# A change to a kernel

A Trainium2 kernel in Tile for eight cores. Each change is traced through the code before it is run; then its result is given, and at the end why.

## The inputs

From the reference program:

~~~python
kernel_name = 'mk_seq_preln_d1_jaxref_r4_0dbe1c'
_drawn_inputs = setup_float32
def setup_float32(seed: int=0):
    np.random.seed(seed)
    _w = jnp.asarray
    def _L0_attn_setup():
        import jax, jax.numpy as jnp
        import numpy as np
        import math
        D_MODEL = 256
        NUM_HEADS = 16
        HEAD = D_MODEL // NUM_HEADS
        EPS = 1e-05
        def _layernorm(x, w, b):
            mean = jnp.mean(x, axis=-1, keepdims=True)
            var = jnp.var(x, axis=-1, keepdims=True)
            return (x - mean) * w / jnp.sqrt(var + EPS) + b
        key = jax.random.key(0)
        ks = jax.random.split(key, 5)
        x = jax.random.normal(ks[0], (2, 512, D_MODEL), dtype=jnp.float32)
        wq = jax.random.uniform(ks[1], (NUM_HEADS, D_MODEL, HEAD), dtype=jnp.float32) * 0.02
        wk = jax.random.uniform(ks[2], (NUM_HEADS, D_MODEL, HEAD), dtype=jnp.float32) * 0.02
        wv = jax.random.uniform(ks[3], (NUM_HEADS, D_MODEL, HEAD), dtype=jnp.float32) * 0.02
        wo = jax.random.uniform(ks[4], (D_MODEL, D_MODEL), dtype=jnp.float32) * 0.02
        ln_w = jnp.ones((D_MODEL,), dtype=jnp.float32)
        ln_b = jnp.zeros((D_MODEL,), dtype=jnp.float32)
        return {'x': x, 'ln_w': ln_w, 'ln_b': ln_b, 'wq': wq, 'wk': wk, 'wv': wv, 'wo': wo}
    _L0_attn_in = _L0_attn_setup()
    def _L0_ffn_setup():
        import jax, jax.numpy as jnp
        import numpy as np
        B, T, E, C, H, G = (2, 512, 8, 256, 512, 16)
        key = jax.random.key(0)
        ks = jax.random.split(key, 7)
        return {'hidden_states': jax.random.normal(ks[0], (B, T, C), jnp.float32), 'w_red': jax.random.normal(ks[1], (C, G), jnp.float32) * 0.02, 'wg': jax.random.normal(ks[2], (E, G), jnp.float32), 'W1': jax.random.normal(ks[3], (E, C, H), jnp.float32) * 0.02, 'b1': jax.random.normal(ks[4], (E, H), jnp.float32) * 0.02, 'W2': jax.random.normal(ks[5], (E, H, C), jnp.float32) * 0.02, 'b2': jax.random.normal(ks[6], (E, C), jnp.float32) * 0.02}
    _L0_ffn_in = _L0_ffn_setup()
    _d = {'L0_attn_x': _L0_attn_in['x'], 'L0_attn_ln_w': _L0_attn_in['ln_w'], 'L0_attn_ln_b': _L0_attn_in['ln_b'], 'L0_attn_wq': _L0_attn_in['wq'], 'L0_attn_wk': _L0_attn_in['wk'], 'L0_attn_wv': _L0_attn_in['wv'], 'L0_attn_wo': _L0_attn_in['wo'], 'L0_ffn_w_red': _L0_ffn_in['w_red'], 'L0_ffn_wg': _L0_ffn_in['wg'], 'L0_ffn_W1': _L0_ffn_in['W1'], 'L0_ffn_b1': _L0_ffn_in['b1'], 'L0_ffn_W2': _L0_ffn_in['W2'], 'L0_ffn_b2': _L0_ffn_in['b2']}
    _x0 = _d['L0_attn_x']
    _d['L0_attn_x'] = jax.random.normal(jax.random.fold_in(jax.random.key(0), 1), (8, 1024, 256), dtype=_x0.dtype)
    del _x0
    return _d
def setup_float32(seed=0):
    import zlib
    import numpy as np
    out = dict(_drawn_inputs(seed))
    spreads = {'L0_attn_ln_w': (1.0, 0.6), 'L0_attn_ln_b': (0.0, 0.404)}
    factors = {'L0_attn_wq': 8.0,
     'L0_attn_wk': 8.0,
     'L0_attn_wv': 8.0,
     'L0_attn_wo': 8.0,
     'L0_ffn_w_red': 7.83,
     'L0_ffn_wg': 7.818,
     'L0_ffn_W1': 7.767,
     'L0_ffn_b1': 64.0,
     'L0_ffn_W2': 7.547,
     'L0_ffn_b2': 200.0}
    for name, (base, spread) in spreads.items():
        noise = np.random.default_rng([zlib.crc32(name.encode()), seed]).standard_normal(out[name].shape)
        drawn = base * np.exp(spread * noise) if base else spread * noise
        out[name] = jnp.asarray(drawn.astype(out[name].dtype))
    for name, factor in factors.items():
        out[name] = (out[name] * factor).astype(out[name].dtype)
    return out
def setup_inputs():
    return {k: jnp.asarray(v).astype(jnp.bfloat16) for k, v in setup_float32(0).items()}
~~~

## The kernel

This version passes the check below. Lines that stand in the diff are not repeated here, as marked.

~~~python
import ml_dtypes
import numpy as np
from concourse import mybir
# ... lines 4 to 26 stand in the diff
    x = ins["L0_attn_x"]
    out = outs[0]
    ctab = nc.inline_tensor(_consts(), name="ctab")
    with (
        tc.sbuf_pool(name="const", bufs=1) as cp,
        tc.sbuf_pool(name="work", bufs=2) as wp,
        tc.sbuf_pool(name="prob", bufs=6) as pp,
# ... lines 34 to 389 stand in the diff
~~~

## The check

Each version is built for the chip and then run in the instruction-level simulator with its race detector on. The run must end, and the outputs must be finite and agree with the reference within bounds. A version can fail by a data race, a semaphore race, a deadlock, NaN or inf, wrong values, a read of memory that it has not written, or a refusal by the build. The simulator fills memory that was never written with NaN and refuses most reads of bytes that still belong to an earlier tile. Tile gives a tile its slot at its first write; tiles of one tag take their slots in the order in which the code first writes them, while other ready work may be reordered; a deadlock over slots is found when the kernel is built. The race detector takes semaphore waits and drains, with what follows from them, as order. Queue order serves between TensorE's matmuls and transposes, except in the row-tile case below; on another engine it does not order a compute instruction's write after an earlier compute instruction's read, whatever the distance. It also counts as data races, when nothing orders them, two engines on one PSUM bank and 32-partition quadrant, reads included; two matmuls from different row tiles of one tiling mode into one bank and quadrant; and two Pool instructions in which different Q7 cores both read or both write the same 16 partitions, the cores being counted from each operand's start partition. A wait on an engine's compute instruction covers its earlier compute instructions. Most reads of SBUF or PSUM bytes last written under another tensor's name are refused, padding included.

## Change 1, to the kernel above

~~~diff
--- before.py
+++ after.py
@@ -4,23 +4,29 @@
 F32 = mybir.dt.float32
 BF = mybir.dt.bfloat16
 U32 = mybir.dt.uint32
+I32 = mybir.dt.int32
 U16 = mybir.dt.uint16
 ACT = mybir.ActivationFunctionType
 ALU = mybir.AluOpType
 AX = mybir.AxisListType
+ENG = mybir.EngineType
 NT = 8
 SHIFT = 55.0
-BATCHES = [[0, 1], [2, 3], [4, 5], [6], [7]]
-GROUPS = [[0, 1, 2, 3], [4, 5, 6], [7]]
+GROUPS = [[0, 1, 2, 3, 4], [5, 6, 7]]
+SENDS = [[0, 1, 2, 3, 4], [5, 6], [7]]
+MAGIC = float(0x5F3759DF)
 def input_shard_spec():
     return {"L0_attn_x": (("core_a", "core_b", "hbm"), None, None)}
 def _consts():
-    c = np.zeros((128, 416), np.float32)
+    c = np.zeros((128, 418), np.float32)
     c[:, 0:128] = np.eye(128)
     c[:, 160:192] = 8.0
+    c[:, 224:256] = 8.0
     for t in range(128):
         c[t, 256 + (127 - t) // 4] = 16.0 ** ((127 - t) % 4)
     c[0, 288:416] = 1.0
+    for p in range(128):
+        c[p, 416 + (p // 16) % 2] = 0.25
     return c.astype(ml_dtypes.bfloat16)
 def kernel(tc, ins, outs):
     nc = tc.nc
@@ -34,356 +40,426 @@
         tc.psum_pool(name="ps_s", bufs=3) as pss,
         tc.psum_pool(name="ps_a", bufs=1) as psa,
         tc.psum_pool(name="ps_m", bufs=1) as psm,
+        tc.manual_schedule(engines={ENG.PE, ENG.Activation, ENG.SP}),
     ):
+        nc.scalar.preload_act_table_set("exp_and_others")
         x_sb = cp.tile([128, NT, 256], BF, name="x_sb")
         xr = x[0].rearrange("(i p) c -> p i c", p=128)
-        nc.sync.dma_start(out=x_sb[:, 0:4, :], in_=xr[:, 0:4, :])
-        ct = cp.tile([128, 416], BF, name="ct")
-        nc.scalar.dma_start(out=ct[:], in_=ctab[:, :])
-        ident, base8, cst, e1 = ct[:, 0:128], ct[:, 128:256], ct[:, 256:288], ct[:, 288:416]
+        ct = cp.tile([128, 418], BF, name="ct")
         lnw = cp.tile([128, 2], BF, name="lnw")
         lnb = cp.tile([128, 2], BF, name="lnb")
-        nc.sync.dma_start(out=lnw[:], in_=ins["L0_attn_ln_w"].rearrange("(k c) -> c k", c=128))
-        nc.scalar.dma_start(out=lnb[:], in_=ins["L0_attn_ln_b"].rearrange("(k c) -> c k", c=128))
-        wqp = cp.tile([128, 2, 16, 32], BF, name="wqp")
-        wkp = cp.tile([128, 2, 16, 32], BF, name="wkp")
+        wq = cp.tile([128, 2, 16, 16], BF, name="wq")
+        wk = cp.tile([128, 2, 16, 16], BF, name="wk")
         wv = cp.tile([128, 2, 16, 16], BF, name="wv")
-        nc.vector.memset(wqp[:], 0.0)
-        nc.vector.memset(wkp[:], 0.0)
-        for kc in range(2):
-            sl = slice(kc * 128, kc * 128 + 128)
-            nc.scalar.dma_start(out=wqp[:, kc, :, 0:16], in_=ins["L0_attn_wq"][:, sl, :].rearrange("h c e -> c h e"))
-            nc.sync.dma_start(out=wkp[:, kc, :, 0:16], in_=ins["L0_attn_wk"][:, sl, :].rearrange("h c e -> c h e"))
-        nc.sync.dma_start(out=x_sb[:, 4:8, :], in_=xr[:, 4:8, :])
-        for kc in range(2):
-            sl = slice(kc * 128, kc * 128 + 128)
-            nc.scalar.dma_start(out=wv[:, kc, :, :], in_=ins["L0_attn_wv"][:, sl, :].rearrange("h c e -> c h e"))
         wo = cp.tile([128, 2, 256], BF, name="wo")
-        nc.sync.dma_start(out=wo[:], in_=ins["L0_attn_wo"].rearrange("(k c) d -> c k d", c=128))
         wred = cp.tile([128, 2, 16], BF, name="wred")
-        nc.sync.dma_start(out=wred[:], in_=ins["L0_ffn_w_red"].rearrange("(k c) g -> c k g", c=128))
         wg = cp.tile([8, 16], BF, name="wg")
-        nc.sync.dma_start(out=wg[:], in_=ins["L0_ffn_wg"][:, :])
         w1s = cp.tile([128, 4, 4, 512], BF, name="w1s")
         w2s = cp.tile([128, 8, 4, 256], BF, name="w2s")
         b1s = cp.tile([128, 4, 512], BF, name="b1s")
         b2s = cp.tile([128, 4, 256], BF, name="b2s")
+        ident, base8, cst, e1 = ct[:, 0:128], ct[:, 128:256], ct[:, 256:288], ct[:, 288:416]
+        def load_heads(dst, src, kc):
+            nc.sync.dma_start(out=dst[:, kc], in_=src[:, kc * 128:kc * 128 + 128, :].rearrange("h c e -> c h e"))
+        nc.sync.dma_start(out=x_sb[:, 0:1, :], in_=xr[:, 0:1, :])
+        nc.sync.dma_start(out=ct[:], in_=ctab[:, :])
+        load_heads(wk, ins["L0_attn_wk"], 0)
+        nc.sync.dma_start(out=lnw[:], in_=ins["L0_attn_ln_w"].rearrange("(k c) -> c k", c=128))
+        nc.sync.dma_start(out=lnb[:], in_=ins["L0_attn_ln_b"].rearrange("(k c) -> c k", c=128))
+        load_heads(wk, ins["L0_attn_wk"], 1)
+        load_heads(wq, ins["L0_attn_wq"], 0)
+        load_heads(wq, ins["L0_attn_wq"], 1)
+        nc.sync.dma_start(out=x_sb[:, 1:4, :], in_=xr[:, 1:4, :])
+        load_heads(wv, ins["L0_attn_wv"], 0)
+        load_heads(wv, ins["L0_attn_wv"], 1)
+        nc.sync.dma_start(out=x_sb[:, 4:8, :], in_=xr[:, 4:8, :])
+        nc.sync.dma_start(out=wo[:], in_=ins["L0_attn_wo"].rearrange("(k c) d -> c k d", c=128))
+        nc.sync.dma_start(out=wred[:], in_=ins["L0_ffn_w_red"].rearrange("(k c) g -> c k g", c=128))
+        nc.sync.dma_start(out=wg[:], in_=ins["L0_ffn_wg"][:, :])
         nc.gpsimd.memset(b1s[:], 0.0)
-        nc.gpsimd.memset(b2s[:], 0.0)
+        for g in range(2):
+            nc.sync.dma_start(out=b1s[32 * g:32 * g + 1], in_=ins["L0_ffn_b1"][4 * g:4 * g + 4, :].unsqueeze(0))
         for g in range(4):
             ps = slice(32 * g, 32 * g + 32)
             e0, kk = 4 * (g % 2), g // 2
             for s in range(4):
                 r0 = 64 * s + 32 * kk
                 nc.sync.dma_start(out=w1s[ps, s], in_=ins["L0_ffn_W1"][e0:e0 + 4, r0:r0 + 32, :].rearrange("e q n -> q e n"))
+        nc.gpsimd.memset(b2s[:], 0.0)
+        for g in range(2):
+            nc.sync.dma_start(out=b2s[32 * g:32 * g + 1], in_=ins["L0_ffn_b2"][4 * g:4 * g + 4, :].unsqueeze(0))
         for g in range(4):
             ps = slice(32 * g, 32 * g + 32)
             e0, kk = 4 * (g % 2), g // 2
             for s in range(8):
                 r0 = 64 * s + 32 * kk
                 nc.sync.dma_start(out=w2s[ps, s], in_=ins["L0_ffn_W2"][e0:e0 + 4, r0:r0 + 32, :].rearrange("e q n -> q e n"))
-        for g in range(2):
-            nc.sync.dma_start(out=b1s[32 * g:32 * g + 1], in_=ins["L0_ffn_b1"][4 * g:4 * g + 4, :].unsqueeze(0))
-            nc.sync.dma_start(out=b2s[32 * g:32 * g + 1], in_=ins["L0_ffn_b2"][4 * g:4 * g + 4, :].unsqueeze(0))
         zeros = cp.tile([128, 272], BF, name="zeros")
         nc.vector.memset(zeros[:], 0.0)
-        eps = cp.tile([128, 1], F32, name="eps")
-        nc.vector.memset(eps[:], 1e-5)
-        nc.scalar.preload_act_table_set("natural_log_exp_and_others")
+        va = cp.tile([128, NT, 16, 17], BF, name="va")
+        nc.gpsimd.memset(va[:, :, :, 16:17], 1.0)
+        zT = [[cp.tile([128, 2, 128], BF, name=f"zT{a}{b}") for b in range(2)] for a in range(2)]
+        gT = [[cp.tile([128, 4, 128], BF, name=f"gT{a}{b}") for b in range(2)] for a in range(2)]
+        for a in range(2):
+            for b in range(2):
+                o = slice(64 - 64 * b, 128 - 64 * b)
+                nc.gpsimd.memset(zT[a][b][o], 0.0)
+                nc.gpsimd.memset(gT[a][b][o], 0.0)
         st = cp.tile([128, NT, 6], F32, name="st")
         mv = cp.tile([128, NT, 2], F32, name="mv")
-        r1 = cp.tile([128, NT], F32, name="r1")
-        r12 = cp.tile([128, NT], F32, name="r12")
-        v2 = cp.tile([128, NT], F32, name="v2")
+        ab = cp.tile([128, 2, NT], F32, name="ab")
+        rr = cp.tile([128, 2, NT], F32, name="rr")
+        r1p = cp.tile([128, NT], F32, name="r1p")
+        m1 = cp.tile([128, NT], F32, name="m1")
         xn = cp.tile([128, NT, 256], BF, name="xn")
         yT = cp.tile([128, 2, NT * 128], BF, name="yT")
         qT = cp.tile([128, 4, NT * 128], BF, name="qT")
-        kT = cp.tile([128, 4, NT * 128], BF, name="kT")
-        va = cp.tile([128, NT, 16, 17], BF, name="va")
-        nc.gpsimd.memset(va[:, :, :, 16:17], 1.0)
+        kT = cp.tile([128, 2, NT * 128], BF, name="kT")
         lnwf = cp.tile([128, 2], F32, name="lnwf")
         lnbf = cp.tile([128, 2], F32, name="lnbf")
-        identf = cp.tile([128, 128], F32, name="identf")
-        def ln_half(hf):
-            ts = slice(4 * hf, 4 * hf + 4)
-            for i in range(4 * hf, 4 * hf + 4):
-                nc.vector.bn_stats(st[:, i, :], x_sb[:, i, :])
-            for i in range(4 * hf, 4 * hf + 4):
-                nc.vector.bn_aggr(mv[:, i, :], st[:, i, :])
-            var = mv[:, ts, 1]
-            nc.scalar.activation(r1[:, ts], var, ACT.Ln, bias=eps[:])
-            nc.scalar.activation(r1[:, ts], r1[:, ts], ACT.Exp, scale=-0.5)
-            nc.vector.tensor_mul(v2[:, ts], var, r1[:, ts])
-            nc.vector.tensor_mul(v2[:, ts], v2[:, ts], r1[:, ts])
-            nc.scalar.activation(r12[:, ts], v2[:, ts], ACT.Ln, bias=eps[:])
-            nc.scalar.activation(r12[:, ts], r12[:, ts], ACT.Exp, scale=-0.5)
-            nc.vector.tensor_mul(r12[:, ts], r12[:, ts], r1[:, ts])
-            for i in range(4 * hf, 4 * hf + 4):
-                nc.vector.tensor_scalar(xn[:, i, :], x_sb[:, i, :], mv[:, i, 0:1], r12[:, i:i + 1], ALU.subtract, ALU.mult)
-        def proj_half(hf, first):
-            for kc in range(2):
-                tp = (pss if first else psm).tile([128, 512], BF, name="tp", tag="s" if first else "misc")
-                for i in range(4):
-                    nc.tensor.transpose(tp[:, i * 128:(i + 1) * 128], xn[:, 4 * hf + i, kc * 128:(kc + 1) * 128], ident)
-                nc.vector.tensor_scalar(yT[:, kc, hf * 512:(hf + 1) * 512], tp[:], lnwf[:, kc:kc + 1], lnbf[:, kc:kc + 1], ALU.mult, ALU.add)
-                yield
-            cs = slice(hf * 512, hf * 512 + 512)
-            for j in range(4):
-                for a, w in ((0, wqp), (1, wkp)):
-                    if first:
-                        p = pss.tile([128, 512], F32, name="pj", tag="s")
-                    else:
-                        p = psm.tile([128, 512], F32, name="pj", tag="misc")
-                    for kc in range(2):
-                        nc.tensor.matmul(p[:], w[:, kc, 4 * j:4 * j + 4, :].rearrange("p a b -> p (a b)"), yT[:, kc, cs], start=kc == 0, stop=kc == 1)
-                    if a == 1:
-                        nc.vector.tensor_copy(kT[:, j, cs], p[:])
-                    elif first:
-                        nc.scalar.activation(qT[:, j, cs], p[:], ACT.Copy, scale=0.25)
-                    else:
-                        nc.vector.tensor_scalar_mul(qT[:, j, cs], p[:], 0.25)
-                    yield
-            for i2 in range(2):
-                if first:
-                    p = pss.tile([128, 2, 256], F32, name="pv", tag="s")
-                else:
-                    p = psm.tile([128, 2, 256], F32, name="pv", tag="misc")
-                for ii in range(2):
-                    i = 4 * hf + 2 * i2 + ii
-                    for kc in range(2):
-                        nc.tensor.matmul(p[:, ii, :], yT[:, kc, i * 128:(i + 1) * 128], wv[:, kc].rearrange("p a b -> p (a b)"), start=kc == 0, stop=kc == 1)
-                i = 4 * hf + 2 * i2
-                nc.vector.tensor_copy(va[:, i:i + 2, :, 0:16], p[:].rearrange("p a (h e) -> p a h e", h=16))
-                yield
+        msk = cp.tile([128, 2], F32, name="msk")
         ghl = cp.tile([128, 2, 16], BF, name="ghl")
-        def gate_weights():
-            nc.gpsimd.tensor_copy(identf[:], ident)
-            wgf = cp.tile([8, 16], F32, name="wgf")
-            wgsq = cp.tile([8, 16], F32, name="wgsq")
-            nc.vector.tensor_copy(wgf[:], wg[:])
-            nc.vector.tensor_mul(wgsq[:], wgf[:], wgf[:])
-            ss = cp.tile([8, 1], F32, name="ss")
-            nc.vector.reduce_sum(ss[:], wgsq[:], axis=AX.X)
-            nc.vector.tensor_scalar_max(ss[:], ss[:], 1e-8)
-            rn = cp.tile([8, 1], F32, name="rn")
-            nc.scalar.activation(rn[:], ss[:], ACT.Ln)
-            nc.scalar.activation(rn[:], rn[:], ACT.Exp, scale=-0.5)
-            wgn = cp.tile([8, 16], F32, name="wgn")
-            nc.vector.tensor_scalar_mul(wgn[:], wgf[:], rn[:])
-            wredf = cp.tile([128, 2, 16], F32, name="wredf")
-            nc.vector.tensor_copy(wredf[:], wred[:])
-            yield
-            gps = psm.tile([128, 512], F32, name="gps", tag="misc")
-            nc.tensor.transpose(gps[0:16, 0:8], wgn[:], identf[0:8, 0:8])
-            for kc in range(2):
-                nc.tensor.transpose(gps[0:16, 128 + kc * 128:256 + kc * 128], wredf[:, kc, :], identf[:])
-            gT = cp.tile([16, 384], F32, name="gT")
-            nc.vector.tensor_copy(gT[:, 0:8], gps[0:16, 0:8])
-            nc.vector.tensor_copy(gT[:, 128:384], gps[0:16, 128:384])
-            yield
-            gp2 = psm.tile([128, 512], F32, name="gp2", tag="misc")
-            for kc in range(2):
-                nc.tensor.matmul(gp2[:, kc * 8:kc * 8 + 8], gT[:, 128 + kc * 128:256 + kc * 128], gT[:, 0:8], start=True, stop=True)
-            gp2v = gp2[:, 0:16].rearrange("p (k e) -> p k e", k=2)
-            nc.vector.tensor_copy(ghl[:, :, 0:8], gp2v)
-            nc.vector.tensor_sub(ghl[:, :, 8:16], gp2v, ghl[:, :, 0:8])
-            yield
-        zT = [cp.tile([128, 2, 4, 128], BF, name=f"zT{a}") for a in range(2)]
-        gTt = [cp.tile([128, 8, 128], BF, name=f"gTt{a}") for a in range(2)]
-        for a in range(2):
-            nc.gpsimd.memset(zT[a][64:128], 0.0)
-            nc.gpsimd.memset(gTt[a][64:128], 0.0)
         tags = cp.tile([128, NT, 32], U16, name="tags")
+        l8 = cp.tile([128, NT, 8], F32, name="l8")
         score = cp.tile([128, NT], F32, name="score")
         x1 = cp.tile([128, NT, 256], F32, name="x1")
         at = cp.tile([128, NT, 256], BF, name="at")
         hs = cp.tile([128, NT, 512], F32, name="hs")
         gs = cp.tile([128, NT, 512], BF, name="gs")
         res = cp.tile([128, NT, 256], BF, name="res")
-        every = [cp.tile([128, 8, len(g), 256], BF, name=f"every{a}") for a, g in enumerate(GROUPS)]
+        every = [cp.tile([128, 8, len(g), 256], BF, name=f"every{a}") for a, g in enumerate(SENDS)]
+        def rsqrt(eng, y, a, t, u):
+            eng.tensor_scalar(y.bitcast(I32), a.bitcast(I32), -0.5, MAGIC, ALU.mult, ALU.add)
+            for _ in range(3):
+                eng.tensor_mul(t, y, y)
+                if eng is nc.vector:
+                    eng.scalar_tensor_tensor(u, a, -0.5, t, ALU.mult, ALU.mult)
+                    eng.scalar_tensor_tensor(y, u, 1.5, y, ALU.add, ALU.mult)
+                else:
+                    eng.tensor_mul(u, a, t)
+                    eng.tensor_scalar(u, u, -0.5, 1.5, ALU.mult, ALU.add)
+                    eng.tensor_mul(y, u, y)
+        def ln(t0, n):
+            ts = slice(t0, t0 + n)
+            for i in range(t0, t0 + n):
+                nc.vector.bn_stats(st[:, i, :], x_sb[:, i, :])
+            for i in range(t0, t0 + n):
+                nc.vector.bn_aggr(mv[:, i, :], st[:, i, :])
+            nc.vector.tensor_scalar_add(ab[:, 0, ts], mv[:, ts, 1], 1e-5)
+            nc.vector.tensor_scalar(ab[:, 1, ts], mv[:, ts, 1], 1.0 + 1e-5, 1e-10, ALU.mult, ALU.add)
+            t = wp.tile([128, 2, n], F32, name=f"lt{n}")
+            u = wp.tile([128, 2, n], F32, name=f"lu{n}")
+            rsqrt(nc.vector, rr[:, :, ts], ab[:, :, ts], t[:], u[:])
+            for i in range(t0, t0 + n):
+                nc.vector.tensor_scalar(xn[:, i, :], x_sb[:, i, :], mv[:, i, 0:1], rr[:, 1, i:i + 1], ALU.subtract, ALU.mult)
+        def base(t0, n):
+            ts = slice(t0, t0 + n)
+            nc.gpsimd.tensor_scalar_add(r1p[:, ts], rr[:, 0, ts], 1.0)
+            nc.gpsimd.tensor_mul(m1[:, ts], mv[:, ts, 0], rr[:, 0, ts])
+            for i in range(t0, t0 + n):
+                nc.gpsimd.tensor_scalar(x1[:, i, :], x_sb[:, i, :], r1p[:, i:i + 1], m1[:, i:i + 1], ALU.mult, ALU.subtract)
+        misc = psm.tile([128, 2, 256], F32, name="misc")
+        turn = [0]
+        def ptile(shape, dt, name, first=False):
+            if first:
+                return pss.tile(shape, dt, name=name, tag="s")
+            v = misc[0:shape[0], turn[0], :]
+            turn[0] ^= 1
+            n = shape[1] * (shape[2] if len(shape) == 3 else 1)
+            if dt == BF:
+                v = v.bitcast(BF)
+            v = v[:, 0:n]
+            if len(shape) == 3:
+                v = v.rearrange("p (a b) -> p a b", a=shape[1])
+            return v
+        def proj(i, first=False):
+            cs = slice(i * 128, i * 128 + 128)
+            tp = ptile([128, 2, 128], BF, "tp", first)
+            for kc in range(2):
+                nc.tensor.transpose(tp[:, kc, :], xn[:, i, kc * 128:(kc + 1) * 128], ident)
+            for kc in range(2):
+                nc.vector.tensor_scalar(yT[:, kc, cs], tp[:, kc, :], lnwf[:, kc:kc + 1], lnbf[:, kc:kc + 1], ALU.mult, ALU.add)
+            yield 2
+            for w, kind in ((wk, 0), (wq, 1)):
+                p = ptile([128, 2, 128], F32, "pj", first)
+                for c in range(2):
+                    for kc in range(2):
+                        nc.tensor.matmul(p[:, c, :], w[:, kc, 8 * c:8 * c + 8, :].rearrange("p a b -> p (a b)"), yT[:, kc, cs], start=kc == 0, stop=kc == 1)
+                if kind == 0:
+                    nc.vector.tensor_copy(kT[:, :, cs], p[:])
+                else:
+                    nc.vector.tensor_mul(
+                        qT[:, :, cs].rearrange("p (c a) t -> p c a t", a=2),
+                        p[:].unsqueeze(2).to_broadcast([128, 2, 2, 128]),
+                        msk[:].unsqueeze(1).unsqueeze(3).to_broadcast([128, 2, 2, 128]))
+                yield 1
+            p = ptile([128, 256], F32, "pv")
+            for kc in range(2):
+                nc.tensor.matmul(p[:], yT[:, kc, cs], wv[:, kc].rearrange("p a b -> p (a b)"), start=kc == 0, stop=kc == 1)
+            nc.vector.tensor_copy(va[:, i, :, 0:16], p[:].rearrange("p (h e) -> p h e", h=16))
+            yield 1
+        def gate_weights():
+            identf = cp.tile([128, 128], F32, name="identf")
+            nc.gpsimd.tensor_copy(identf[:], ident)
+            wgf = cp.tile([8, 16], F32, name="wgf")
+            wgsq = cp.tile([8, 16], F32, name="wgsq")
+            ss = cp.tile([8, 1], F32, name="ss")
+            rn = cp.tile([8, 1], F32, name="rn")
+            t = cp.tile([8, 1], F32, name="gwt")
+            u = cp.tile([8, 1], F32, name="gwu")
+            wgn = cp.tile([8, 16], F32, name="wgn")
+            wredf = cp.tile([128, 2, 16], F32, name="wredf")
+            nc.gpsimd.tensor_copy(wgf[:], wg[:])
+            nc.gpsimd.tensor_mul(wgsq[:], wgf[:], wgf[:])
+            nc.vector.reduce_sum(ss[:], wgsq[:], axis=AX.X)
+            nc.gpsimd.tensor_scalar_max(ss[:], ss[:], 1e-8)
+            rsqrt(nc.gpsimd, rn[:], ss[:], t[:], u[:])
+            nc.gpsimd.tensor_scalar_mul(wgn[:], wgf[:], rn[:])
+            nc.gpsimd.tensor_copy(wredf[:], wred[:])
+            yield 4
+            gps = ptile([16, 256], F32, "gps")
+            for kc in range(2):
+                nc.tensor.transpose(gps[:, kc * 128:128 + kc * 128], wredf[:, kc, :], identf[:])
+            wT = cp.tile([16, 256], F32, name="wT")
+            nc.vector.tensor_copy(wT[:], gps[:])
+            gp1 = ptile([16, 8], F32, "gp1")
+            nc.tensor.transpose(gp1[:], wgn[:], identf[0:8, 0:8])
+            gn = cp.tile([16, 8], F32, name="gn")
+            nc.vector.tensor_copy(gn[:], gp1[:])
+            yield 2
+            gp2 = ptile([128, 2, 8], F32, "gp2")
+            for kc in range(2):
+                nc.tensor.matmul(gp2[:, kc, :], wT[:, kc * 128:128 + kc * 128], gn[:], start=True, stop=True)
+            nc.vector.tensor_copy(ghl[:, :, 0:8], gp2[:])
+            nc.vector.tensor_sub(ghl[:, :, 8:16], gp2[:], ghl[:, :, 0:8])
+            yield 1
         def divide(i, acc):
-            m1 = wp.tile([128, 1], F32, name="m1")
-            r1p = wp.tile([128, 1], F32, name="r1p")
-            av = acc[:, 0:272].rearrange("p (h e) -> p h e", e=17)
+            av = acc[:].rearrange("p (h e) -> p h e", e=17)
             rl = wp.tile([128, 16], F32, name="rl")
             nc.vector.reciprocal(rl[:], av[:, :, 16])
             nc.vector.tensor_mul(at[:, i, :].rearrange("p (h e) -> p h e", h=16), av[:, :, 0:16], rl[:].unsqueeze(2).to_broadcast([128, 16, 16]))
-            nc.vector.tensor_mul(m1[:], mv[:, i, 0:1], r1[:, i:i + 1])
-            nc.vector.tensor_scalar_add(r1p[:], r1[:, i:i + 1], 1.0)
-            nc.vector.tensor_scalar(x1[:, i, :], x_sb[:, i, :], r1p[:], m1[:], ALU.mult, ALU.subtract)
-        def post(bi):
-            tiles = BATCHES[bi]
-            n = len(tiles)
-            t0 = tiles[0]
-            tp = psm.tile([128, 2, 2, 128], BF, name="tpa", tag="misc")
-            for a, i in enumerate(tiles):
-                for kc in range(2):
-                    nc.tensor.transpose(tp[:, a, kc, :], at[:, i, kc * 128:(kc + 1) * 128], ident)
-            aT = wp.tile([128, 2, 2, 128], BF, name="aT")
-            nc.vector.tensor_copy(aT[:, 0:n], tp[:, 0:n])
-            yield
-            ow = psm.tile([128, 2, 256], F32, name="ow", tag="misc")
-            for a in range(n):
-                for kc in range(2):
-                    nc.tensor.matmul(ow[:, a], aT[:, a, kc, :], wo[:, kc, :], start=kc == 0, stop=kc == 1)
-            nc.vector.tensor_add(x1[:, t0:t0 + n, :], ow[:, 0:n], x1[:, t0:t0 + n, :])
-            st2 = wp.tile([128, 2, 6], F32, name="st2")
-            mv2 = wp.tile([128, 2, 2], F32, name="mv2")
-            for a in range(n):
-                nc.vector.bn_stats(st2[:, a], x1[:, t0 + a])
-            for a in range(n):
-                nc.vector.bn_aggr(mv2[:, a], st2[:, a])
-            rs = wp.tile([128, 2], F32, name="rs")
-            nc.scalar.activation(rs[:, 0:n], mv2[:, 0:n, 1], ACT.Ln, bias=eps[:])
-            nc.scalar.activation(rs[:, 0:n], rs[:, 0:n], ACT.Exp, scale=-0.5)
-            z = wp.tile([128, 2, 256], BF, name="z")
-            for a in range(n):
-                nc.vector.tensor_scalar(z[:, a], x1[:, t0 + a], mv2[:, a, 0:1], rs[:, a:a + 1], ALU.subtract, ALU.mult)
-            yield
-            zTb = zT[bi % 2]
-            tp2 = psm.tile([64, 2, 4, 128], BF, name="tpz", tag="misc")
-            for a in range(n):
+        hdone = set()
+        def post(i):
+            last = i == NT - 1
+            tp = ptile([128, 2, 128], BF, "tpa")
+            for kc in range(2):
+                nc.tensor.transpose(tp[:, kc, :], at[:, i, kc * 128:(kc + 1) * 128], ident)
+            aT = wp.tile([128, 2, 128], BF, name="aT")
+            nc.vector.tensor_copy(aT[:], tp[:])
+            yield 1
+            ow = ptile([128, 256], F32, "ow")
+            for kc in range(2):
+                nc.tensor.matmul(ow[:], aT[:, kc, :], wo[:, kc, :], start=kc == 0, stop=kc == 1)
+            nc.vector.tensor_add(x1[:, i, :], ow[:], x1[:, i, :])
+            st2 = wp.tile([128, 6], F32, name="st2")
+            mv2 = wp.tile([128, 2], F32, name="mv2")
+            nc.vector.bn_stats(st2[:], x1[:, i, :])
+            nc.vector.bn_aggr(mv2[:], st2[:])
+            rs = wp.tile([128, 4], F32, name="rs")
+            eng = nc.vector if last else nc.gpsimd
+            eng.tensor_scalar_add(rs[:, 0:1], mv2[:, 1:2], 1e-5)
+            rsqrt(eng, rs[:, 1:2], rs[:, 0:1], rs[:, 2:3], rs[:, 3:4])
+            z = wp.tile([128, 256], BF, name="z")
+            nc.vector.tensor_scalar(z[:], x1[:, i, :], mv2[:, 0:1], rs[:, 1:2], ALU.subtract, ALU.mult)
+            yield 4
+            ze, zo = zT[i % 2]
+            tp2 = ptile([128, 2, 128], BF, "tpz")
+            for kc in range(2):
+                nc.tensor.transpose(tp2[:, kc, :], z[:, kc * 128:(kc + 1) * 128], ident)
+            nc.vector.tensor_copy(ze[0:64], tp2[0:64])
+            nc.vector.tensor_copy(zo[64:128], tp2[64:128])
+            yield 2
+            lg = ptile([128, 16], F32, "lg")
+            for kc in range(2):
+                for b, zz in enumerate((ze, zo)):
+                    nc.tensor.matmul(lg[:], zz[:, kc, :], ghl[:, kc, :], start=kc + b == 0, stop=kc + b == 2)
+            lo = wp.tile([128, 8], F32, name="lo")
+            nc.vector.tensor_copy(lo[:], lg[:, 8:16])
+            nc.vector.tensor_add(l8[:, i], lg[:, 0:8], lo[:])
+            mx = wp.tile([128, 8], F32, name="mx")
+            ix = wp.tile([128, 8], U32, name="ix")
+            nc.vector.max_with_indices(mx[:], ix[:], l8[:, i])
+            ixf = wp.tile([128, 1], F32, name="ixf")
+            nc.vector.tensor_copy(ixf[:], ix[:, 0:1])
+            tb = wp.tile([128, 128], BF, name="tb")
+            nc.vector.tensor_scalar(tb[:], base8, ixf[:], None, ALU.add)
+            nc.vector.tensor_scalar(l8[:, i], l8[:, i], mx[:, 0:1], None, ALU.subtract)
+            yield 2
+            tg = ptile([128, 32], F32, "tg")
+            nc.tensor.matmul(tg[:], tb[:], cst, start=True, stop=True)
+            nc.vector.tensor_copy(tags[:, i, :], tg[:])
+            yield 1
+            for hf in range(2):
+                hsl = slice(256 * hf, 256 * hf + 256)
+                h = ptile([128, 256], F32, "h")
+                nc.tensor.matmul_sparse(h[:], e1, tags[:, i, :], b1s[:, :, hsl], start=True, stop=False)
                 for s in range(4):
-                    nc.tensor.transpose(tp2[:, a, s, :], z[:, a, s * 64:(s + 1) * 64], ident)
-            nc.vector.tensor_copy(zTb[0:64, 0:n], tp2[:, 0:n])
-            yield
-            lg = psm.tile([128, 2, 16], F32, name="lg", tag="misc")
-            for a in range(n):
-                for s in range(4):
-                    nc.tensor.matmul(lg[:, a], zTb[:, a, s, :], gz[:, s, :], start=s == 0, stop=s == 3)
-            lo = wp.tile([128, 2, 8], F32, name="lo")
-            nc.vector.tensor_copy(lo[:, 0:n], lg[:, 0:n, 8:16])
-            l8 = wp.tile([128, 2, 8], F32, name="l8")
-            nc.vector.tensor_add(l8[:, 0:n], lg[:, 0:n, 0:8], lo[:, 0:n])
-            tb = wp.tile([128, 2, 128], BF, name="tb")
-            for a in range(n):
-                mx = wp.tile([128, 8], F32, name="mx")
-                ix = wp.tile([128, 8], U32, name="ix")
-                nc.vector.max_with_indices(mx[:], ix[:], l8[:, a])
-                ixf = wp.tile([128, 1], F32, name="ixf")
-                nc.vector.tensor_copy(ixf[:], ix[:, 0:1])
-                nc.vector.tensor_scalar(tb[:, a], base8, ixf[:], None, ALU.add)
-                nm = wp.tile([128, 1], F32, name="nm")
-                nc.vector.tensor_scalar_mul(nm[:], mx[:, 0:1], -1.0)
-                e8 = wp.tile([128, 8], F32, name="e8")
-                se = wp.tile([128, 1], F32, name="se")
-                nc.scalar.activation(e8[:], l8[:, a], ACT.Exp, bias=nm[:], accum_out=se[:])
-                nc.vector.reciprocal(score[:, t0 + a:t0 + a + 1], se[:])
-            yield
-            tg = psm.tile([128, 2, 32], F32, name="tg", tag="misc")
-            for a in range(n):
-                nc.tensor.matmul(tg[:, a], tb[:, a], cst, start=True, stop=True)
-            nc.vector.tensor_copy(tags[:, t0:t0 + n, :], tg[:, 0:n])
-            yield
-            for a, i in enumerate(tiles):
-                h = psm.tile([128, 512], F32, name="h", tag="misc")
-                nc.tensor.matmul_sparse(h[:], e1, tags[:, i, :], b1s[:], start=True, stop=False)
-                for s in range(4):
-                    nc.tensor.matmul_sparse(h[:], zTb[:, a, s, :], tags[:, i, :], w1s[:, s], start=False, stop=s == 3)
-                if i == NT - 1:
-                    nc.scalar.activation(gs[:, i, :], h[:], ACT.Gelu)
+                    nc.tensor.matmul_sparse(h[:], zT[i % 2][s % 2][:, s // 2, :], tags[:, i, :], w1s[:, s, :, hsl], start=False, stop=s == 3)
+                if last:
+                    nc.scalar.activation(gs[:, i, hsl], h[:], ACT.Gelu)
                 else:
-                    nc.vector.tensor_copy(hs[:, i, :], h[:])
-                yield
-            for gi, grp in enumerate(GROUPS):
-                if grp[-1] == tiles[-1]:
-                    yield from second(gi)
-        def second(gi):
-            grp = GROUPS[gi]
+                    nc.vector.tensor_copy(hs[:, i, hsl], h[:])
+                yield 1
+            hdone.add(i)
+            if i == GROUPS[0][-1]:
+                gelu_group(0)
+            elif i == NT - 1:
+                scores(1)
+                push(second(i))
+        def scores(gi):
+            t0, n = GROUPS[gi][0], len(GROUPS[gi])
+            ts = slice(t0, t0 + n)
+            e = wp.tile([128, n, 8], F32, name=f"e{n}")
+            if gi == 0:
+                nc.scalar.activation(e[:], l8[:, ts], ACT.Exp)
+                se = wp.tile([128, n], F32, name=f"se{n}")
+                nc.vector.reduce_sum(se[:], e[:], axis=AX.X)
+            else:
+                nc.scalar.activation(e[:], l8[:, ts], ACT.Tanh, scale=0.5)
+                nc.vector.tensor_scalar(e[:], e[:], -1.0, 1.0, ALU.mult, ALU.add)
+                nc.vector.reciprocal(e[:], e[:])
+                se = wp.tile([128, n], F32, name=f"se{n}")
+                nc.vector.reduce_sum(se[:], e[:], axis=AX.X)
+                nc.vector.tensor_scalar(se[:], se[:], 2.0, -8.0, ALU.mult, ALU.add)
+            nc.vector.reciprocal(score[:, ts], se[:])
+        def gelu_group(gi):
+            if gi == 0:
+                scores(0)
+                todo = GROUPS[0]
+            else:
+                todo = GROUPS[1][:-1]
+            nc.scalar.preload_act_table_set("gelu_and_others")
+            for i in todo:
+                nc.scalar.activation(gs[:, i, :], hs[:, i, :], ACT.Gelu)
+            if gi == 0:
+                nc.scalar.preload_act_table_set("exp_and_others")
+            for i in todo:
+                push(second(i), 3)
+        def second(i):
+            ge, go = gT[i % 2]
+            tp = ptile([128, 4, 128], BF, "tpg")
+            for s in range(4):
+                nc.tensor.transpose(tp[:, s, :], gs[:, i, s * 128:(s + 1) * 128], ident)
+            nc.vector.tensor_copy(ge[0:64], tp[0:64])
+            nc.vector.tensor_copy(go[64:128], tp[64:128])
+            yield 2
+            o = ptile([128, 256], F32, "o")
+            nc.tensor.matmul_sparse(o[:], e1, tags[:, i, :], b2s[:], start=True, stop=False)
+            for s in range(8):
+                nc.tensor.matmul_sparse(o[:], gT[i % 2][s % 2][:, s // 2, :], tags[:, i, :], w2s[:, s], start=False, stop=s == 7)
+            nc.vector.scalar_tensor_tensor(res[:, i, :], o[:], score[:, i:i + 1], x1[:, i, :], ALU.mult, ALU.add)
+            yield 1
+            for gi, grp in enumerate(SENDS):
+                if grp[-1] == i:
+                    send(gi)
+        def send(gi):
+            grp = SENDS[gi]
             t0, n = grp[0], len(grp)
-            if grp[-1] != NT - 1:
-                nc.scalar.activation(gs[:, t0:t0 + n, :], hs[:, t0:t0 + n, :], ACT.Gelu)
-                yield
-            for i in grp:
-                gt = gTt[i % 2]
-                tp = psm.tile([64, 8, 128], BF, name="tpg", tag="misc")
-                for s in range(8):
-                    nc.tensor.transpose(tp[:, s, :], gs[:, i, s * 64:(s + 1) * 64], ident)
-                nc.vector.tensor_copy(gt[0:64], tp[:])
-                yield
-                o = psm.tile([128, 256], F32, name="o", tag="misc")
-                nc.tensor.matmul_sparse(o[:], e1, tags[:, i, :], b2s[:], start=True, stop=False)
-                for s in range(8):
-                    nc.tensor.matmul_sparse(o[:], gt[:, s, :], tags[:, i, :], w2s[:, s], start=False, stop=s == 7)
-                nc.vector.scalar_tensor_tensor(res[:, i, :], o[:], score[:, i:i + 1], x1[:, i, :], ALU.mult, ALU.add)
-                yield
-            sl = slice(t0, t0 + n)
             ev = every[gi]
             with tc.collective(replica_groups=[list(range(8))], shared_outs=[ev[:]], sems=1) as cc:
                 (recv,) = cc.sems
                 cc.remote_dma_broadcast_einops(
-                    ev[:].rearrange("p r a c -> p r (a c)"), res[:, sl].rearrange("p a c -> p (a c)"), remote_sem=recv, repeat="R p f -> S p R f")
+                    ev[:].rearrange("p r a c -> p r (a c)"), res[:, t0:t0 + n].rearrange("p a c -> p (a c)"), remote_sem=recv, repeat="R p f -> S p R f")
                 cc.wait_inc(recv, 16, acquire=[ev[:]])
             for r in range(8):
-                eng = nc.sync if r % 2 == 0 else nc.scalar
-                eng.dma_start(out=out[r, t0 * 128:(t0 + n) * 128, :].rearrange("(a p) c -> p a c", p=128), in_=ev[:, r])
-            yield
-        gz = cp.tile([128, 4, 16], BF, name="gz")
-        def gate_spread():
-            nc.gpsimd.memset(gz[:], 0.0)
-            for s in range(4):
-                kc, hf = divmod(s, 2)
-                nc.vector.tensor_copy(gz[0:64, s, :], ghl[64 * hf:64 * hf + 64, kc, :])
-            yield
-        fillers = []
+                nc.sync.dma_start(out=out[r, t0 * 128:(t0 + n) * 128, :].rearrange("(a p) c -> p a c", p=128), in_=ev[:, r])
+        slot = [0]
+        queue = []
+        def push(gen, lag=0, front=False):
+            e = [gen, slot[0] + lag]
+            if front:
+                queue.insert(0, e)
+            else:
+                queue.append(e)
+            return e
+        def step(e):
+            try:
+                e[1] = slot[0] + next(e[0])
+                return True
+            except StopIteration:
+                queue.remove(e)
+                return False
         def fill(n):
-            while n > 0 and fillers:
-                try:
-                    next(fillers[0])
-                    n -= 1
-                except StopIteration:
-                    fillers.pop(0)
-        def drain_all():
-            while fillers:
-                fill(100)
-        ln_half(0)
+            for e in list(queue):
+                if n <= 0:
+                    break
+                if e in queue and e[1] <= slot[0]:
+                    if step(e):
+                        n -= 1
+            slot[0] += 1
+        def finish(e):
+            while e in queue:
+                step(e)
+        ln(0, 1)
         nc.vector.tensor_copy(lnwf[:], lnw[:])
         nc.vector.tensor_copy(lnbf[:], lnb[:])
-        for _ in proj_half(0, True):
+        nc.vector.tensor_copy(msk[:], ct[:, 416:418])
+        for _ in proj(0, True):
             pass
-        ln_half(1)
-        fillers.append(proj_half(1, False))
-        fillers.append(gate_weights())
-        fillers.append(gate_spread())
-        pend = []
+        ln(1, 3)
+        base(0, 4)
+        projs = {1: push(proj(1))}
         def pv(item):
             i, tb, Ps, acc, last = item
             for pr in range(2):
                 for gi in range(2):
                     for j in range(4):
-                        hh = 4 * j + 2 * pr + gi
+                        hh = 8 * (j // 2) + 2 * (2 * pr + gi) + j % 2
                         nc.tensor.matmul(acc[:, hh * 17:hh * 17 + 17], Ps[pr][:, gi, j, :], va[:, tb, hh, :], start=False, stop=last, skip_group_check=True)
             if last:
                 divide(i, acc)
-                for bi, tl in enumerate(BATCHES):
-                    if tl[-1] == i:
-                        fillers.append(post(bi))
+                push(post(i), 2)
+        units = []
         for i in range(NT):
-            if i == 4:
-                drain_all() if False else None
             order = [i] + list(range(i))
-            acc = None
             for n, tb in enumerate(order):
-                sps = [pss.tile([128, 2, 4, 128], F32, name=f"sp{pr}", tag="s") for pr in range(2)]
-                for j in range(4):
-                    for g in range(4):
-                        gr = slice(32 * g, 32 * g + 32)
-                        nc.tensor.matmul(sps[g // 2][:, g % 2, j, :], kT[gr, j, tb * 128:(tb + 1) * 128], qT[gr, j, i * 128:(i + 1) * 128], start=True, stop=True)
-                Ps = []
-                for pr in range(2):
-                    P = pp.tile([128, 2, 4, 128], BF, name="P")
-                    nc.scalar.activation(P[:], sps[pr][:], ACT.Exp, bias=-SHIFT)
-                    if tb == i:
-                        Pf = P[:].rearrange("p a b c -> p (a b c)")
-                        nc.gpsimd.affine_select(Pf, Pf, pattern=[[0, 8], [1, 128]], compare_op=ALU.is_ge, fill=0.0, base=0, channel_multiplier=-1)
-                    Ps.append(P)
-                if pend:
-                    pv(pend.pop(0))
-                if acc is None:
-                    acc = psa.tile([128, 512], F32, name="acc")
-                    nc.tensor.matmul(acc[:, 0:272], zeros[:, 0:128], zeros[:, 0:272], start=True, stop=False, skip_group_check=True)
-                pend.append((i, tb, Ps, acc, n == len(order) - 1))
-                fill(4 if i < 4 else 2)
+                units.append((i, tb, n == 0, n == len(order) - 1))
+        accs = {}
+        def qk(u):
+            i, tb, first, last = units[u]
+            sps = [pss.tile([128, 2, 4, 128], F32, name=f"sp{pr}", tag="s") for pr in range(2)]
+            for j in range(4):
+                for g in range(4):
+                    gr = slice(32 * g, 32 * g + 32)
+                    nc.tensor.matmul(sps[g // 2][:, g % 2, j, :], kT[gr, j // 2, tb * 128:(tb + 1) * 128], qT[gr, j, i * 128:(i + 1) * 128], start=True, stop=True)
+            return sps
+        pend = []
+        nxt = qk(0)
+        for u, (i, tb, first, last) in enumerate(units):
+            sps = nxt
+            Ps = []
+            for pr in range(2):
+                P = pp.tile([128, 2, 4, 128], BF, name="P")
+                nc.scalar.activation(P[:], sps[pr][:], ACT.Exp, bias=-SHIFT)
+                if tb == i:
+                    Pf = P[:].rearrange("p a b c -> p (a b c)")
+                    nc.gpsimd.affine_select(Pf, Pf, pattern=[[0, 8], [1, 128]], compare_op=ALU.is_ge, fill=0.0, base=0, channel_multiplier=-1)
+                Ps.append(P)
+            if first:
+                if i == 0:
+                    projs[2] = push(proj(2))
+                    push(gate_weights())
+                elif i == 1:
+                    ln(4, 4)
+                    base(4, 4)
+                    projs[3] = push(proj(3), front=True)
+                elif i + 2 < NT:
+                    projs[i + 2] = push(proj(i + 2), front=True)
+            fill(2)
+            if last and i + 1 < NT:
+                finish(projs[i + 1])
+            if u + 1 < len(units):
+                nxt = qk(u + 1)
+            if pend and not pend[0][4] or len(pend) > 0:
+                pv(pend.pop(0))
+            if i not in accs:
+                acc = psa.tile([128, 272], F32, name="acc")
+                nc.tensor.matmul(acc[:], zeros[:, 0:128], zeros[:], start=True, stop=False, skip_group_check=True)
+                accs[i] = acc
+            pend.append((i, tb, Ps, accs[i], last))
+            fill(1)
         while pend:
             pv(pend.pop(0))
-        drain_all()
+        gelu_group(1)
+        while queue:
+            fill(4)
~~~

### Trace

1. The hunks, in order.
   - Head: adds `I32`, `ENG`, `SENDS`, `MAGIC`, regroups `GROUPS`. `_consts` grows to 418 columns, with 8.0 also at 224:256 and a 0.25 head mask at 416:418.
   - Pools: `manual_schedule` for PE, Activation and SP.
   - Loads: all on SP; `wq` and `wk` lose their padding; `kT` shrinks to two chunks.
   - Buffers: even/odd pairs `zT`, `gT`; `l8` for all tiles; `every` follows `SENDS`.
   - LayerNorm: `rsqrt` by bit trick and Newton replaces Ln/Exp; the residual base moves to Pool.
   - PSUM: one bank `misc`, two halves in turn through `ptile`.
   - Work generators `proj`, `gate_weights`, `post`, `second` yield lags; `scores`, `gelu_group`, `send` are new.
   - Main loop: `units`, `qk` one ahead, `fill`, `finish`, and a tail.

2. Head layout. `qT[:, 2c+a]` holds chunk c times `msk[:, a]`, where `c[p, 416 + (p // 16) % 2] = 0.25`. Quadrant g of chunk c holds heads 8c+2g and 8c+2g+1; the mask zeroes one of them. The score for (g, j) therefore belongs to head 8(j//2)+2g+j%2. `hh = 8 * (j // 2) + 2 * (2 * pr + gi) + j % 2` with g = 2pr+gi agrees. For g=3, j=3 both give 15. It closes.

3. Sparse rows. Tags come from `tb` transposed against `cst`, so partition m has nibble base8[m]+ix. Rows 0–31 and 64–95 now give ix, and rows 32–63 and 96–127 give 8+ix. Inferring from the weight layout, where g=0,1 carries kk=0 and g=2,3 carries kk=1, nibble//4 is g and nibble%4 the slot. Odd slices now lie on partitions 64–127 in `zo`/`go`, with zeros in 0–63 from `o = slice(64 - 64 * b, 128 - 64 * b)`. Row 64+q reaches weight row 64s+q, as 0+q did. The new 224:256 columns serve that; consistent.

4. PSUM. `pss` takes 3 × 4 KiB = 6 banks, `psa` one, `psm` one: eight. In `qk`, g picks tile g//2 and bank g%2, so each row tile has its own bank. In `misc`, does a `start=True` in one half spoil an open group in the other? The skill's PSUM page says such a matmul clears bits of the whole bank, not data. Every group in `misc` begins and ends within one generator step, and no yield lies inside. PE follows the written order, so no open group is cut. Sizes: `tpg` is 512 bf16 = 1 KiB, exactly half. Pool never gets a PSUM operand: `rs`, `mv2`, `x1`, `wgf` are SBUF.

5. `rsqrt`. The fp32 arithmetic on int bits near 1e9 rounds by tens of units, negligible before three Newton rounds. `ab[:, 1]` = var(1+1e-5)+1e-10 equals the old product (var+eps)(var/(var+eps)+eps). Good.

6. `scores(1)` formula: 1/(1−tanh(x/2)) = (1+e^x)/2. Summed over 8, doubled, less 8, this gives the sum of e^x. Values are right when the call comes. When does it come? Only in `post`, `elif i == NT - 1: scores(1)`, after both halves of h for tile 7. It writes `score[:, 5:8]`, and nothing else does.

7. Who reads `score[:, 5:6]`? `second(5)` does: `nc.vector.scalar_tensor_tensor(res[:, i, :], o[:], score[:, i:i + 1], ...)`. It is pushed by `gelu_group(1)`, which in its else branch runs no `scores`, over `GROUPS[1][:-1]` = [5, 6], with lag 3. Does the queue hold it behind `post(7)`? The tail is run with S the slot after the main loop.
   - The remaining `pend` entry runs `pv`, then `push(post(i), 2)`: `post(7)` ready at S+2.
   - `gelu_group(1)` pushes `second(5)` and `second(6)`, ready at S+3.
   - S+2: `post(7)` does `tpa`, ready S+3.
   - S+3: `post(7)` does `ow`, ready S+7 by `yield 4`; `second(5)` and `second(6)` do `tpg`, ready S+5 by `yield 2`.
   - S+5: `second(5)` runs its sparse matmuls and reads `score[:, 5:6]`; `second(6)` reads `score[:, 6:7]`.
   - S+7 `tpz`, S+9 `lg`, S+11 `tg`, S+12 and S+13 the h halves, S+14 `scores(1)`.

8. Could leftovers delay `second(5)` past S+14? `fill(4)` allows four steps a slot. The older entries are at most the end of `post(6)`. That one was pushed at u=28, and fifteen fills follow; uncontended it steps at offsets 2, 3, 7, 9, 11, 12 and 13. So little remains, and there is room for `second` at S+5 or soon after. Nothing in `fill` or `step` looks at `score`. `hdone` is filled and never tested. The read is therefore written about nine slots before the write.

9. What does the read find? `score` is in `cp` with bufs=1. Its first write is `scores(0)`, columns 0–4, so the tile has its slot; columns 5 and 6 have no write before the read. Tile derives order from written order, so the later `scores(1)` becomes a write after a read and must wait; reordering on Vector cannot put it first. There is thus no race, only unwritten bytes, which the simulator holds as NaN. `res[:, 5]` = o·NaN + x1 is NaN, and `send(1)` carries it to every core.

10. Remaining places. Every `proj` is finished before its `qk` by `finish(projs[i + 1])`; keys 1 to 7 are all pushed. `gate_weights` stands before `post(0)` in the queue with ready slots well ahead of `lg` (about slot 12), so `ghl` is written first. The first-group seconds follow `scores(0)` in `gelu_group(0)`. `hs[6]` ends one or two slots before `gelu_group(1)` if uncontended; this is tight, with the same kind of failure if missed.

11. Weighing. The layout, PSUM and arithmetic changes close. The scheduling of `second(5)` and `second(6)` ahead of `scores(1)` is certain on every schedule. The cause is a read of two never-written columns inside a tile that already owns its slot; no earlier tile's bytes are involved, so it should surface as NaN in `res` for tiles 5 and 6 rather than as a refused read. The forecast is failure by NaN, with the unwritten read as the nearest other label.

Verdict before the run: it produces NaN or inf (chance of passing: 4 in 100).

### Result

The version read memory that it had not written, or went out of bounds.

~~~text
concourse.bass_interp.WorkerFailure: Worker process crashed during simulation: 1 (exit code 1), 2 (exit code 1), 4 (exit code 1)
Worker 1 raised RuntimeError: Attempt to read data for sbuf tensor hs_237 (id: 49) accessed memory that's partially uninitialized
(The other workers' errors are in this exception's `raised`, and on stderr.)
~~~

## Trying a fix

Worker 1 reads `hs_237` partly uninitialized. Step 10 called `hs[6]` tight; counting slots shows it missed. `post(4)` ends at slot 49, the seconds of tiles 0 to 4 hold the queue until 61, and `post(6)` starts there: `ow` 62, `tpz` 66, `lg` 68, `tg` 70, first h half 71. The tail's `gelu_group(1)`, at slot 72, reads all of `hs[:, 6]`. A repair must finish those posts first, as `finish` does for `proj`; a longer lag would still be a guess. Two slips of the same kind remain: scores 5 and 6, read before `scores(1)` (steps 7 to 9), and `gT[0]`, which `second(4)` rewrites at slot 58 before `second(2)` reads it at 59. Scores are split by tiles, and a generator waits while its pair is held.

~~~diff
--- before.py
+++ after.py
@@ -305,11 +305,11 @@
                 gelu_group(0)
             elif i == NT - 1:
-                scores(1)
+                scores([i])
                 push(second(i))
-        def scores(gi):
-            t0, n = GROUPS[gi][0], len(GROUPS[gi])
+        def scores(tiles):
+            t0, n = tiles[0], len(tiles)
             ts = slice(t0, t0 + n)
             e = wp.tile([128, n, 8], F32, name=f"e{n}")
-            if gi == 0:
+            if t0 == 0:
                 nc.scalar.activation(e[:], l8[:, ts], ACT.Exp)
                 se = wp.tile([128, n], F32, name=f"se{n}")
@@ -325,6 +325,6 @@
         def gelu_group(gi):
             if gi == 0:
-                scores(0)
                 todo = GROUPS[0]
+                scores(todo)
             else:
                 todo = GROUPS[1][:-1]
@@ -334,7 +334,12 @@
             if gi == 0:
                 nc.scalar.preload_act_table_set("exp_and_others")
+            else:
+                scores(todo)
             for i in todo:
                 push(second(i), 3)
         def second(i):
+            while i % 2 in held:
+                yield 1
+            held.add(i % 2)
             ge, go = gT[i % 2]
             tp = ptile([128, 4, 128], BF, "tpg")
@@ -348,4 +353,5 @@
             for s in range(8):
                 nc.tensor.matmul_sparse(o[:], gT[i % 2][s % 2][:, s // 2, :], tags[:, i, :], w2s[:, s], start=False, stop=s == 7)
+            held.discard(i % 2)
             nc.vector.scalar_tensor_tensor(res[:, i, :], o[:], score[:, i:i + 1], x1[:, i, :], ALU.mult, ALU.add)
             yield 1
@@ -364,4 +370,5 @@
             for r in range(8):
                 nc.sync.dma_start(out=out[r, t0 * 128:(t0 + n) * 128, :].rearrange("(a p) c -> p a c", p=128), in_=ev[:, r])
+        held = set()
         slot = [0]
         queue = []
@@ -409,5 +416,6 @@
             if last:
                 divide(i, acc)
-                push(post(i), 2)
+                posts[i] = push(post(i), 2)
+        posts = {}
         units = []
         for i in range(NT):
@@ -461,4 +469,6 @@
         while pend:
             pv(pend.pop(0))
+        for i in GROUPS[1][:-1]:
+            finish(posts[i])
         gelu_group(1)
         while queue:
~~~

Both h halves of tiles 5 and 6 now precede their Gelu, and their scores precede both seconds. The held set stops `second(4)` from rewriting `gT[0]` until the matmuls of `second(2)` stand in the order; waiting ends because slots keep advancing. The score tiles of size 3 become sizes 2 and 1, a few dozen bytes more. What remains is whatever the early stop hid: the tail's Tanh scores, the last two collectives, races and the final comparison. Passing is likelier than not. Chance of passing: 75 in 100.

The patched version passed the check.

With `finish(posts[i])`, the split scores and the `held` wait together, no read is refused and the values hold; it was not run on a chip. The slot count itself rests on the code, and the message's "partially uninitialized" fits it: at slot 72 only the first half of `hs[:, 6]` is written. No hunk was tested alone. This cures the fault. It gives up the interleaving of the end of `post(6)` with the tail, and a `second` now waits while its `gT` pair is held. `zT[i % 2]` has no such wait: it still rests on the slot count, and would merit one.

## Why change 1 failed

The deciding rule is in the code and the message: Tile orders what is written, and a read written before its write gets no wait. Before the change `fill` always ran `fillers[0]` to its end before the next generator, and Gelu stood inside `second`, reached by `yield from` at the end of `post`, so every h, score and transpose buffer was complete by then.

The second and third faults, real by the code though no run showed either alone, follow the same rule and its reverse. The reads of the scores of tiles 5 and 6 stood ahead of their write. In `gT[0]` the later write stood ahead of the earlier read in the written order, so Tile would have kept the wrong data in place without any race.

A chip would be harmed too: Gelu would take whatever bytes SBUF held (not run).

The trace in hindsight. The outcome differed: the trace forecast NaN from `score`, while the run refused a read of `hs`, which comes earlier. Step 10 came nearest ("this is tight") but left the contention uncounted.

Step 11 is false: "NaN in `res` for tiles 5 and 6 rather than as a refused read"; the simulator refuses most reads of unwritten bytes, this one of `score` included. Step 9's end is false in the same way: the read of `score` would be refused, so no NaN would reach `res` or `send(1)`. Step 10's "`lg` (about slot 12)" is false: contended, it comes at slot 18.

Step 7's `score` fault is real by the code, though no run shows it; the patched version calls `scores(todo)` before the seconds are pushed. The trace missed the reuse of `gT[0]` by `second(4)`; there `while i % 2 in held:` now protects.

To carry over. When generators stepped under a budget with lags decide the written order, check that each read, inside the queue or outside it, stands after the writes of all that it reads, and that each rewrite of a shared buffer stands after the last read of what it held. Enforce this in the code, as `finish` and `held` do, or count the slots with contention.
